# A change to a kernel

A Trainium2 kernel in raw Bass. Each change is traced through the code before it is run; then its result is given, and at the end why.

## The inputs

From the reference program:

~~~python
kernel_name = 'mk_vit_tower_d1_tok_img4096_r4_020dea'
~~~

The reference program's inputs, by name, type and shape:

~~~text
x: float32 [32, 64, 64, 2]
L0_tok_A_abslog: float32 [64, 64]
L0_tok_A_phase: float32 [64, 64]
L0_attn_wq: float32 [1024, 1024]
L0_attn_wk: float32 [1024, 1024]
L0_attn_wv: float32 [1024, 1024]
L0_attn_wo: float32 [1024, 1024]
L0_ffn_qweight: int32 [8, 1024, 32]
L0_ffn_lut4: float32 [1024, 16]
L0_ffn_lut8: float32 [1024, 256]
L0_ffn_bias: float32 [1024]
~~~

## The kernel

This version passes the check below. Parts that the changes do not touch are left out, as marked.

~~~python
from contextlib import ExitStack
import numpy as np
import concourse.bass as bass
import concourse.mybir as mybir
F32, F16, I32, U16 = mybir.dt.float32, mybir.dt.float16, mybir.dt.int32, mybir.dt.uint16
ALU, ACT, AX = mybir.AluOpType, mybir.ActivationFunctionType, mybir.AxisListType
P = 128
IMAGES, T, N = 32, 64, 64
L = 1024
TOKENS = IMAGES * T
TILES = TOKENS // P
IMGS = P // T
HEADS, HD = 32, 32
KT = L // P
HALF = 512
L1, L2, L3, L4 = 4, 256, 16, 16
HC = 4
STAGES = 4
CHUNKS = T // HC
PIECES = 4 * KT
# ... lines 21 to 27 left out
J = 74
# ... lines 29 to 33 left out
LUT = 16
# ... lines 35 to 37 left out
TERMS = LUT - 1
def shape_constants():
# ... lines 40 to 45 left out
    m = np.concatenate([16.0 * np.arange(L3), np.arange(L4), 256.0 * np.arange(L1), [1.0]])
    mults = np.broadcast_to(m, (P, JM)).astype(np.float32)
# ... lines 48 to 53 left out
def build(nc, a, out):
    ctx = ExitStack()
    with ctx:
# ... lines 57 to 60 left out
        h0_dram = nc.dram_tensor("h0_scratch", (L1, IMAGES, T, L2), F32, kind="Internal").ap()
        h1_dram = nc.dram_tensor("h1_scratch", (TILES, P, L), F32, kind="Internal").ap()
        wf_dram = nc.dram_tensor("wf_scratch", (P, 4 * 2, DQ_STEPS, P), F16, kind="Internal").ap()
        h0_rows = h0_dram.rearrange("a c h l -> a (c h) l").rearrange("a (n p) l -> n p a l", p=P)
        weights = sb("weights", [P, PIECES, 2, L], F16)
# ... lines 66 to 90 left out
        A = carver()
        w_stage = A(F32, STAGES, L)
        table = A(F32, T, J)
        abslog, phase = A(F32, T), A(F32, T)
        gr, gi, g_t1, g_t2, g_t3 = (A(F32, T) for _ in range(5))
        gp1, gp2, gp_t = (A(F32, T, L1) for _ in range(3))
        mults_s = A(F32, JM)
# ... lines 98 to 104 stand in the diff
        B = carver()
        scores = B(F32, 2, CH, T)
        o_n = B(F32, L)
        o_t = B(F16, 2, KT, P)
        p_t = B(F16, 2, CH, P)
        h_in = B(F32, L)
        x_t = B(F16, 2, KT, P)
        q_t, k_t = B(F16, 2, KT, P), B(F16, 2, KT, P)
# ... lines 113 to 118 left out
        dq_lut = B(F32, LUT)
        dq_w = B(F32, HALF)
        dq_term = B(F32, 2, HALF)
        dq_idx = B(U16, HALF)
        dq_mask = B(U16, 4, HALF)
        dq_planes = dq_mask[:, 3].bitcast(I32).rearrange("p (w a) -> p w a", w=WORDS)
# ... lines 125 to 135 left out
        xc_t = C(F16, 2, 2, KT, P)
        xn = C(F32, 2, L)
        wf = weights[:, 0:KT, :, :].rearrange("p k s o -> p (k s o)").rearrange("p (k s t o) -> p k s t o", k=4, s=2, t=DQ_STEPS)
        banks = [ctx.enter_context(nc.psum_tensor(f"bank{i}", [P, HALF], F32)) for i in range(8)]
# ... lines 140 to 146 stand in the diff
            "v_pe v_hi_ready v_lo_ready s_pe s_masked s_max s_sub s_exp pt_pe pt_hi pt_lo av_pe av_inv o_ready "
            "ot_pe ot_hi ot_lo wo_pe h1_ready res_loaded h1_stored zeros_ready "
            "dq_loaded lut_loaded lut_ready dq_step dqt_pe dqt_hi dqt_lo dq_stored "
            "wf_loaded wf_last_loaded eps_b eps_c carrier_ready bias_loaded hc_loaded_0 hc_loaded_1 hc_loaded_2 hc_loaded_3 cln_step cvar_ready crstd_ready cxn_ready cb_ready cxt_pe cxt_hi cxt_lo f_pe f_out out_stored_0 out_stored_1 out_stored_2 out_stored_3").split()}
# ... lines 151 to 161 left out
        def col(name):
            s, n = COLS[name]
            return slice(s, s + n)
        @block.sync
        def _(sp):
            for dst, name in ((abslog, "abslog_t"), (phase, "phase_t"), (mults_s, "c_mults")):
                sp.dma_start(dst, a[name]).then_inc(S["ab_loaded"], 16)
            for dst, name in ((ident[:], "c_ident"), (rot_c[:], "c_rot"), (mask[:], "c_mask"), (shifts[:], "c_shifts")):
                sp.dma_start(dst, a[name]).then_inc(S["const_loaded"], 16)
            def load_piece(m, slot, first=False):
                if not first:
                    sp.wait_ge(S["w_lo"], m - STAGES + 1)
                sp.dma_start(w_stage[:, slot], a["w_t"][m]).then_inc(S[f"w_loaded_{slot}"], 16)
            def load_pieces(m0, m1):
# ... lines 176 to 199 stand in the diff
            four_chunks(CHUNKS // STAGES - 1, last=True)
            for par in range(2):
                sp.wait_ge(S[f"h0_stored_{par}"], 16 * CHUNKS // 2)
            def load_h(t):
                sp.dma_start(h_in.rearrange("p (a l) -> p a l", a=L1), h0_rows[t]).then_inc(S["h_loaded"], 16)
# ... lines 205 to 212 left out
            def turn(t, more, more_ln):
# ... lines 214 to 216 left out
                if not (isinstance(t, int) and t == 0):
                    sp.wait_ge(S["dq_sum"], TERMS * t)
                sp.dma_start(dq_words, a["qwords"][t]).then_inc(S["dq_loaded"], 16)
                sp.dma_start(dq_lut, a["lut4_steps"][t]).then_inc(S["lut_loaded"], 16)
# ... lines 221 to 226 left out
                sp.dma_start(h_res.rearrange("p (a l) -> p a l", a=L1), h0_rows[t]).then_inc(S["res_loaded"], 16)
# ... lines 228 to 239 left out
            def prefetch_c():
                sp.wait_ge(S["v_pe"], 2 * TILES)
                sp.wait_ge(S["q_stacked"], 16 * 12 * TILES)
                sp.wait_ge(S["k_stacked"], 16 * 12 * TILES)
# ... lines 244 to 248 left out
                sp.wait_ge(S["av_pe"], NCH * TILES)
# ... lines 250 to 253 left out
            load_pieces(CHUNKS + STAGES, 3 * KT + KT // 2)
            stack(q_t, q3, (0, 1, 0), 0, S["q_stacked"], S["qt_hi"], S["qt_lo"])
            load_pieces(3 * KT + KT // 2, PIECES)
            stack(k_t, k3, (0, 0, 1), 0, S["k_stacked"], S["kt_hi"], S["kt_lo"])
            turn(0, True, True)
            with sp.Fori(1, TILES - 2) as t:
                turn(t, True, True)
            turn(TILES - 2, True, False)
            turn(TILES - 1, False, False)
            sp.wait_ge(S["h1_stored"], 16 * TILES)
# ... lines 264 to 278 left out
            for slot in range(SLOTS):
                sp.wait_ge(S[f"out_stored_{slot}"], 16 * TILES // SLOTS)
        @block.tensor
        def _(pe):
            def mix(g, par, first=False):
# ... lines 284 to 288 left out
                for h in range(HC):
                    o = banks[2 * par + h // 2][:, (h % 2) * L2:(h % 2 + 1) * L2]
                    nc.tensor.matmul(o, w_pow[:, par, h], q1_pow[:, par, h], start=True, stop=False)
                    last = nc.tensor.matmul(o, w_pow[:, par, h], q2_pow[:, par, h], start=False, stop=True)
                    if h % 2:
                        last.then_inc(S["mixed"], 1)
# ... lines 295 to 299 left out
            def transpose8(src, b0, b1, done):
                for k in range(KT):
                    last = nc.tensor.transpose((b0 if k < 4 else b1)[:, (k % 4) * P:(k % 4 + 1) * P],
                                               src[:, k * P:(k + 1) * P], ident[:])
                    if k % 4 == 3:
                        last.then_inc(done, 1)
            def product(bank, x, w, half, done, part=(0, KT)):
                for k in range(*part):
                    for n, (xp, wp) in enumerate(((0, 0), (0, 1), (1, 0))):
                        last = nc.tensor.matmul(bank[:, :], x[:, xp, k], w(k, wp, half), start=(k == 0 and n == 0),
                                                stop=(k == KT - 1 and n == 2))
                if part[1] == KT:
                    last.then_inc(done, 1)
            def w_of(mat):
                return lambda k, part, half: weights[:, mat * KT + k, part, half * HALF:(half + 1) * HALF]
            FRONT, BACK = (0, KT // 2), (KT // 2, KT)
# ... lines 316 to 320 left out
            def weight_transposes(t):
                pe.wait_ge(S["dq_sum"], TERMS * (t + 1))
                for k in range(4):
                    last = nc.tensor.transpose(out_bank[:, k * P:(k + 1) * P], dq_w[:, k * P:(k + 1) * P], ident[:])
                last.then_inc(S["dqt_pe"], 1)
            def body(t, att, qkv, ln):
                u = t + 1
                if qkv:
                    pe.wait_ge(S["xt_lo"], 2 * u + 2)
                    if att and not (isinstance(t, int) and t == 0):
# ... lines 331 to 335 left out
                def score_chunk(c):
                    for b in range(2):
                        if c:
                            pe.wait_ge(S["s_masked"], 16 * t + 4 * c - 2 + 2 * b)
                        for h in range(4):
                            head = c * CH + b * 4 + h
                            last = nc.tensor.matmul(M[b][:, h * P:(h + 1) * P], q3[0:96, head], k3[0:96, head],
                                                    start=True, stop=True)
                        last.then_inc(S["s_pe"], 1)
                def prob_transposes(c):
                    pe.wait_ge(S["s_exp"], 8 * t + 2 * c + 2)
                    for b in range(2):
                        if c:
                            pe.wait_ge(S["pt_lo"], 8 * t + 2 * c - 1 + b)
                        for h in range(4):
                            last = nc.tensor.transpose(M[2 + b][:, h * P:(h + 1) * P], probs[:, c % 2, b * 4 + h], ident[:])
                        last.then_inc(S["pt_pe"], 1)
                def values_chunk(c):
# ... lines 354 to 358 left out
                    for h in range(CH):
# ... lines 360 to 363 left out
                        last = nc.tensor.matmul(o, p_t[:, 1, h], v_hi[:, head], start=False, stop=True)
                    last.then_inc(S["av_pe"], 1)
                if att:
                    if not (isinstance(t, int) and t == 0):
                        pe.wait_ge(S["ot_lo"], 2 * t)
                    score_chunk(0)
                if qkv:
                    product(G[0], x_t, Q, 0, S["q_pe"], BACK)
                if att:
                    score_chunk(1)
                if qkv:
# ... lines 375 to 381 stand in the diff
                    product(G[1], x_t, Q, 1, S["q_pe"], BACK)
                    product(G[2], x_t, K, 0, S["k_pe"], FRONT)
                if att:
# ... lines 385 to 391 stand in the diff
                    if att:
                        pe.wait_ge(S["s_masked"], 16 * t + 16)
                    transpose8(rot, M[0], M[1], S["qt_pe"])
                    product(G[0], x_t, K, 1, S["k_pe"], FRONT)
                if att:
                    values_chunk(1)
                    prob_transposes(2)
                if qkv:
                    product(G[0], x_t, K, 1, S["k_pe"], BACK)
                    if not att:
                        pe.wait_ge(S["w_lo"], 3 * KT)
                    product(G[1], x_t, V, 0, S["v_pe"], FRONT)
                if att:
                    values_chunk(2)
                    prob_transposes(3)
                if qkv:
# ... lines 408 to 410 left out
                if qkv:
# ... lines 412 to 416 left out
                if att and not qkv:
# ... lines 418 to 420 left out
                if att:
                    pe.wait_ge(S["o_ready"], 4 * t + 4)
                    if qkv:
                        pe.wait_ge(S["qt_lo"], 2 * u + 2)
                    transpose8(o_n, M[0], M[1], S["ot_pe"])
                if qkv:
# ... lines 427 to 429 left out
                if att:
                    if isinstance(t, int) and t == 0:
                        pe.wait_ge(S["w_lo"], PIECES)
                    pe.wait_ge(S["ot_lo"], 2 * t + 2)
                    if qkv:
                        pe.wait_ge(S["v_lo_ready"], 2 * u + 1)
                    product(G[0], o_t, O, 0, S["wo_pe"])
                    if qkv:
                        weight_transposes(t)
                    product(G[1], o_t, O, 1, S["wo_pe"])
                    if not qkv:
                        weight_transposes(t)
            pe.wait_ge(S["xn_ready"], 1)
            pe.wait_ge(S["h0_copied"], 2 * CHUNKS)
            transpose8(h_in, M[2], M[3], S["xt_pe"])
            pe.wait_ge(S["xt_lo"], 2)
            pe.wait_ge(S["w_lo"], 2 * KT)
# ... lines 447 to 449 left out
            with pe.Fori(1, TILES - 2) as t:
                body(t, True, True, True)
            body(TILES - 2, True, True, False)
            body(TILES - 1, True, False, False)
# ... lines 454 to 460 left out
            def pair(g, first=False, last=False):
                for par in range(2):
# ... lines 463 to 466 left out
                    elif par:
                        pe.wait_ge(S["h1_ready"], 2 * TILES)
# ... lines 469 to 480 left out
        def _(act):
            act.wait_ge(S["logs_ready"], 1)
            nc.scalar.activation(powers, powers, ACT.Exp).then_inc(S["powers_ready"], 1)
            re, im, both = slice(0, N), slice(N, P), slice(0, P)
            def sine(name, rows, m, sign):
                nc.scalar.activation(table[rows, :, col(name)], turns[rows, :, m], ACT.Sin,
                                     scale=sign * UNDER_TWO_PI).then_inc(S["table_sin"], 1)
            def cosine(name, rows, m, sign):
                bias_at = half_pi[rows, 0:1] if sign > 0 else half_pi[rows, 1:2]
                nc.scalar.activation(table[rows, :, col(name)], turns_abs[rows, :, m], ACT.Sin, bias=bias_at,
                                     scale=-sign * UNDER_TWO_PI).then_inc(S["table_sin"], 1)
            act.wait_ge(S["turns_ready"], 1)
# ... lines 493 to 497 left out
            act.wait_ge(S["turns_ready"], 2)
# ... lines 499 to 506 left out
            def piece_hi(g, slot):
                act.wait_ge(S[f"w_loaded_{slot}"], 16 * (g + 1))
                nc.scalar.activation(weights[:, STAGES * g + slot, 0], w_stage[:, slot], ACT.Copy, scale=WS).then_inc(S["w_hi"], 1)
            def pieces_hi(m0, m1):
                for g in range(m0 // STAGES, m1 // STAGES):
                    for slot in range(STAGES):
                        piece_hi(g, slot)
            def four_chunks(g, first=False):
                for k in range(STAGES):
                    n, par = STAGES * g + k, k % 2
                    if k < STAGES - 1:
                        piece_hi(g, k + 1)
                    else:
                        piece_hi(g + 1, 0)
                    for b in range(2):
                        act.wait_ge(S["mixed"], 2 * n + b + 1)
                        if first and k < 2:
                            if b == 0:
                                act.wait_ge(S["table_ready"], 3)
                                act.wait_ge(S["x_ready"], 1)
                        else:
                            act.wait_ge(S[f"h0_stored_{par}"], 16 * (2 * g + k // 2))
                        nc.scalar.activation(h0_stage[:, par, 2 * b:2 * b + 2].rearrange("p h l -> p (h l)"),
                                             banks[2 * par + b][:, :], ACT.Copy).then_inc(S["h0_copied"], 1)
            piece_hi(0, 0)
            four_chunks(0, True)
            with act.Fori(1, CHUNKS // STAGES) as g:
                four_chunks(g)
# ... lines 535 to 547 left out
            def body(t, att, qkv, ln):
# ... lines 549 to 559 left out
                def p_hi(c):
                    for b in range(2):
                        act.wait_ge(S["pt_pe"], 8 * t + 2 * c + b + 1)
                        if b == 0:
                            act.wait_ge(S["av_pe"], 4 * t + c)
                        nc.scalar.activation(p_t[:, 0, 4 * b:4 * b + 4].rearrange("p k t -> p (k t)"), M[2 + b][:, :],
                                             ACT.Copy, scale=PS).then_inc(S["pt_hi"], 1)
                def dq_terms(v0, v1):
                    if v0 == 0:
                        act.wait_ge(S["lut_loaded"], 16 * t + 16)
                    for v in range(v0, v1):
                        act.wait_ge(S["dq_masked"], LUT * t + v + 1)
                        if v and not (isinstance(t, int) and TERMS * t + v <= 2):
                            act.wait_ge(S["dq_sum"], TERMS * t + max(v - 2, 0))
                        nc.scalar.activation(dq_term[:, v % 2] if v else dq_w, dq_mask[:, v % 4], ACT.Copy,
                                             scale=dq_lut[:, v:v + 1]).then_inc(S["dq_termed"], 1)
                def dq_hi():
                    act.wait_ge(S["dqt_pe"], t + 1)
                    act.wait_ge(S["dq_stored"], 16 * t)
                    nc.scalar.activation(dq_t[:, :, 0], out_bank[:, :].rearrange("p (k o) -> p k o", k=4), ACT.Copy,
# ... lines 580 to 587 stand in the diff
                    dq_terms(2, 4)
                    exps(3)
                    p_hi(2)
                    dq_terms(4, 6)
                    p_hi(3)
                    hi8(xc_t[:, 0], M[2], M[3], S["cxt_pe"], S["cxt_hi"], 0, XS)
# ... lines 594 to 600 stand in the diff
                    exps(0)
                if qkv:
                    act.wait_ge(S["kt_pe"], 2 * u)
                    if att:
                        act.wait_ge(S["h1_stored"], 16 * t)
                    scale_half(u, 0, G[0], S["q_pe"], S["q_scaled"])
                if att:
                    p_hi(0)
                    exps(1)
                    dq_terms(0, 2)
                if qkv:
                    scale_half(u, 1, G[1], S["q_pe"], S["q_scaled"])
                if att:
                    p_hi(1)
                    dq_terms(2, 4)
                    exps(2)
                    exps(3)
                    dq_terms(4, 6)
                if qkv:
                    act.wait_ge(S["q_stacked"], 16 * 12 * u)
                    hi8(q_t, M[0], M[1], S["qt_pe"], S["qt_hi"], 2 * u, 1.0)
                    if not att:
                        pieces_hi(3 * KT, 3 * KT + KT // 2)
                    scale_half(u, 0, G[2], S["k_pe"], S["k_scaled"])
                if att:
                    dq_terms(6, 8)
                    p_hi(2)
                if qkv:
                    scale_half(u, 1, G[0], S["k_pe"], S["k_scaled"])
                if att:
                    p_hi(3)
                    dq_terms(8, 12)
                if qkv:
# ... lines 634 to 640 stand in the diff
                    dq_terms(12, 14)
                    act.wait_ge(S["wo_pe"], 2 * t)
                    hi8(o_t, M[0], M[1], S["ot_pe"], S["ot_hi"], 2 * t, 1.0)
                    dq_terms(14, 16)
                if qkv:
# ... lines 646 to 649 left out
                    dq_hi()
            act.wait_ge(S["const_loaded"], 64)
            hi8(x_t, M[2], M[3], S["xt_pe"], S["xt_hi"], 0, XS)
            for m in range(2 * KT + 1, 3 * KT):
# ... lines 654 to 659 stand in the diff
            body(TILES - 2, True, True, False)
            body(TILES - 1, True, False, False)
            def c_turn(t, par):
                act.wait_ge(S["f_pe"], 2 * t - 2) if not (isinstance(t, int) and t < 2) else None
                hi8(xc_t[:, par], M[0], M[1], S["cxt_pe"], S["cxt_hi"], 2 * t, XS)
            c_turn(1, 1)
            with act.Fori(1, TILES // 2) as g:
# ... lines 667 to 669 left out
        def _(dve):
            V = nc.vector
            st = Step(dve, S["table_step"])
# ... lines 673 to 678 left out
            dve.wait_ge(S["ab_loaded"], 48)
            ph_k, u_turn = g_t1, g_t2
            st.link(V.tensor_scalar(ph_k, phase, 1.0 / TWO_PI, MAGIC, ALU.mult, ALU.add))
            st.link(V.tensor_scalar(ph_k, ph_k, MAGIC, None, ALU.subtract))
            st.link(V.scalar_tensor_tensor(phase, ph_k, -TWO_PI, phase, ALU.mult, ALU.add))
            st.link(V.tensor_scalar(u_turn, phase, 1.0 / TWO_PI, None, ALU.mult))
            full = [P, T, JM]
            st.link(V.tensor_tensor(turns, u_turn.unsqueeze(2).broadcast_to(full), mults_s.unsqueeze(1).broadcast_to(full), ALU.mult))
            st.link(V.tensor_scalar(turns_abs, turns, MAGIC, MAGIC, ALU.add, ALU.subtract))
            V.tensor_tensor(turns, turns, turns_abs, ALU.subtract).then_inc(S["turns_ready"], 1)
            dve.wait_ge(S["turns_ready"], 1)
            V.scalar_tensor_tensor(turns_abs, turns, -1.0, turns, ALU.mult, ALU.max).then_inc(S["turns_ready"], 1)
            st.link(V.tensor_tensor(g_t1, abslog, abslog, ALU.mult))
            st.link(V.tensor_tensor(g_t3, phase, phase, ALU.mult))
            st.link(V.tensor_tensor(g_t1, g_t1, g_t3, ALU.add))
            st.link(V.reciprocal(g_t1, g_t1))
            def times_powers(first, n, m):
                shape = [P, T, 2, n]
                v = table[:, :, first:first + 2 * n].rearrange("p t (two n) -> p t two n", two=2)
                V.tensor_tensor(v, v, powers[:, :, m].unsqueeze(2).broadcast_to(shape), ALU.mult).then_inc(S["table_ready"], 1)
            dve.wait_ge(S["powers_ready"], 1)
            dve.wait_ge(S["table_sin"], 8)
            times_powers(COLS["ar"][0], 1, AC)
            times_powers(COLS["p1"][0], L1, PC)
            ar, ai = table[:, :, col("ar")], table[:, :, col("ai")]
            a3 = lambda x: x.unsqueeze(2)
            dve.wait_ge(S["table_ready"], 2)
            st.link(V.tensor_scalar(ar, ar, 1.0, None, ALU.subtract))
            V.tensor_tensor(a3(gr), ar, a3(abslog), ALU.mult).then_inc(S["table_step"], 1)
            V.tensor_tensor(a3(g_t2), ai, a3(phase), ALU.mult).then_inc(S["table_step"], 1)
            V.tensor_tensor(a3(gi), ai, a3(abslog), ALU.mult).then_inc(S["table_step"], 1)
            st.n += 3
            st.link(V.tensor_tensor(a3(g_t3), ar, a3(phase), ALU.mult))
            V.tensor_tensor(gr, gr, g_t2, ALU.add).then_inc(S["table_step"], 1)
            st.n += 1
            st.link(V.tensor_tensor(gi, gi, g_t3, ALU.subtract))
            V.scalar_tensor_tensor(gr, gr, 2.0, g_t1, ALU.mult, ALU.mult).then_inc(S["table_step"], 1)
            st.n += 1
            st.link(V.scalar_tensor_tensor(gi, gi, 2.0, g_t1, ALU.mult, ALU.mult))
            s4 = [P, T, L1]
            p1, p2 = table[:, :, col("p1")], table[:, :, col("p2")]
            gr4, gi4 = a3(gr).broadcast_to(s4), a3(gi).broadcast_to(s4)
            st.link(V.tensor_tensor(gp1, p1, gr4, ALU.mult))
            st.link(V.tensor_tensor(gp_t, p2, gi4, ALU.mult))
            st.link(V.tensor_tensor(gp1, gp1, gp_t, ALU.add))
            st.link(V.tensor_tensor(gp2, p2, gr4, ALU.mult))
            st.link(V.tensor_tensor(gp_t, p1, gi4, ALU.mult))
            V.tensor_tensor(gp2, gp2, gp_t, ALU.subtract).then_inc(S["gp_ready"], 1)
            dve.wait_ge(S["table_sin"], 13)
            times_powers(COLS["y1"][0], L4, YC)
            dve.wait_ge(S["gp_ready"], 1)
            dve.wait_ge(S["table_ready"], 3)
            dve.wait_ge(S["x_ready"], 1)
            def piece_lo(m, slot):
                dve.wait_ge(S["w_hi"], m + 1)
                V.scalar_tensor_tensor(weights[:, m, 1], w_stage[:, slot], WS, weights[:, m, 0], ALU.mult,
                                       ALU.subtract).then_inc(S["w_lo"], 1)
            def pieces_lo(m0, m1):
                for m in range(m0, m1):
                    piece_lo(m, m % STAGES)
            def four_chunks(g, first=False):
                for k in range(STAGES):
                    n, par = STAGES * g + k, k % 2
                    hs = bass.ds(n * HC, HC)
# ... lines 743 to 751 stand in the diff
                                    table[:, hs, col("y1")].unsqueeze(2).broadcast_to(sq), ALU.mult).then_inc(S["q1_ready"], 1)
                    dve.wait_ge(S["wt_mult"], n + 1)
                    dve.wait_ge(S["w_mult"], n + 1)
                    V.tensor_tensor(w_pow[:, par], w_pow[:, par], w_tmp[:, par], ALU.add).then_inc(S["w_ready"], 1)
                    piece_lo(n, k)
            four_chunks(0, True)
            with dve.Fori(1, CHUNKS // STAGES) as g:
                four_chunks(g)
            def lo8(dst, b0, b1, ready, done, count, scale):
                for b, bank in enumerate((b0, b1)):
                    dve.wait_ge(ready, count + b + 1)
                    V.scalar_tensor_tensor(dst[:, 1, 4 * b:4 * b + 4].rearrange("p k t -> p (k t)"), bank[:, :], scale,
                                           dst[:, 0, 4 * b:4 * b + 4].rearrange("p k t -> p (k t)"), ALU.mult,
# ... lines 765 to 773 left out
            def norm_b(t):
                dve.wait_ge(S["rstd_ready"], t + 1)
                V.tensor_scalar(h_in, h_in, mv[:, 0:1], rstd[:, 1:2], ALU.subtract, ALU.mult).then_inc(S["xn_ready"], 1)
            def rotate_half(u, half, bank, ready, done):
# ... lines 778 to 780 left out
                V.scalar_tensor_tensor(o[:, 0], b[:, 1], rot_c[:, 2:3], o[:, 0], ALU.mult, ALU.add).then_inc(done, 1)
                V.scalar_tensor_tensor(o[:, 1], b[:, 0], rot_c[:, 1:2], o[:, 1], ALU.mult, ALU.add).then_inc(done, 1)
            def values_half(u, half, bank):
                dve.wait_ge(S["v_hi_ready"], 2 * u + half + 1)
                hs = slice(16 * half, 16 * half + 16)
                V.scalar_tensor_tensor(v_lo[:, hs, 0:HD], bank[:, :].rearrange("p (h d) -> p h d", d=HD), XS / (XS * WS),
                                       v_hi[:, hs, 0:HD], ALU.mult, ALU.subtract).then_inc(S["v_lo_ready"], 1)
            def stats_c(t, g, slot):
                norm_stats(hc[:, slot], statc, mvc, t, (S[f"hc_loaded_{slot}"], 16 * g + 16), S["cln_step"], S["cvar_ready"])
            def norm_c(t, slot, first=False):
                if not first:
                    dve.wait_ge(S["cxt_pe"], 2 * t - 2)
                dve.wait_ge(S["crstd_ready"], t + 1)
                V.tensor_scalar(xn[:, slot % 2], hc[:, slot], mvc[:, 0:1], rstdc[:, 1:2], ALU.subtract,
                                ALU.mult).then_inc(S["cxn_ready"], 1)
            def bias_c(t, slot):
                dve.wait_ge(S["cxn_ready"], t + 1)
                V.tensor_tensor(hc[:, slot], hc[:, slot], bias, ALU.add).then_inc(S["cb_ready"], 1)
            DQ = PLANES + 7
            def body(t, att, qkv, ln):
                u = t + 1
                dq = Step(dve, S["dq_step"], DQ, t)
                def masked(c):
                    for b in range(2):
                        dve.wait_ge(S["s_pe"], 8 * t + 2 * c + b + 1)
                        if b == 0:
                            dve.wait_ge(S["s_exp"], 8 * t + 2 * c - 2 if c >= 2 else 8 * t)
                        for i in range(IMGS):
                            r = slice(i * T, i * T + T)
                            src = M[b][r, :].rearrange("p (h s) -> p h s", h=4)[:, :, i * T:i * T + T]
                            V.tensor_tensor(scores[r, c % 2, 4 * b:4 * b + 4], src, mask[r, :].unsqueeze(1).broadcast_to([T, 4, T]),
                                            ALU.add).then_inc(S["s_masked"], 1)
                    dve.wait_ge(S["s_masked"], 16 * t + 4 * c + 4)
                    V.reduce_max(mx[:, c % 2], scores[:, c % 2], AX.X).then_inc(S["s_max"], 1)
                def p_lo(c):
                    for b in range(2):
                        dve.wait_ge(S["pt_hi"], 8 * t + 2 * c + b + 1)
                        V.scalar_tensor_tensor(p_t[:, 1, 4 * b:4 * b + 4].rearrange("p k t -> p (k t)"), M[2 + b][:, :], PS,
                                               p_t[:, 0, 4 * b:4 * b + 4].rearrange("p k t -> p (k t)"), ALU.mult,
                                               ALU.subtract).then_inc(S["pt_lo"], 1)
                def normalise(c):
                    dve.wait_ge(S["av_pe"], 4 * t + c + 1)
                    o = out_bank[:, 0:CH * VW].rearrange("p (h d) -> p h d", d=VW)
                    V.reciprocal(inv.unsqueeze(2), o[:, :, HD:VW]).then_inc(S["av_inv"], 1)
# ... lines 825 to 827 left out
                    V.tensor_tensor(o_n[:, c * CH * HD:(c + 1) * CH * HD].rearrange("p (h d) -> p h d", d=HD), o[:, :, 0:HD],
                                    inv.unsqueeze(2).broadcast_to([P, CH, HD]), ALU.mult).then_inc(S["o_ready"], 1)
                def dq_index():
                    dve.wait_ge(S["dq_loaded"], 16 * t + 16)
                    dve.wait_ge(S["dqt_pe"], t)
                    dve.wait_ge(S["dq_termed"], LUT * t)
                    d4 = dq_planes.rearrange("p w (a k) -> p w a k", a=PLANES)
                    s4 = [P, WORDS, 4]
                    for pl in range(PLANES):
                        V.tensor_tensor(d4[:, :, pl], dq_words[:, pl].unsqueeze(2).broadcast_to(s4),
                                        shifts[:, 4 * pl:4 * pl + 4].unsqueeze(1).broadcast_to(s4),
# ... lines 839 to 842 left out
                def dq_nibbles():
                    full = [P, WORDS, PLANES * 4]
                    dq.link(V.tensor_tensor(dq_planes, dq_planes, shifts[:, 16:32].unsqueeze(1).broadcast_to(full),
# ... lines 846 to 850 left out
                    codes = dq_w.bitcast(I32)
                    dq.link(V.tensor_tensor(codes.rearrange("p (w m k) -> p w m k", m=8, k=4),
                                            d4[:, :, 0].unsqueeze(2).broadcast_to(full),
                                            shifts[:, 32:40].unsqueeze(1).unsqueeze(3).broadcast_to(full),
# ... lines 855 to 865 stand in the diff
                                           ALU.mult, ALU.subtract).then_inc(S["dqt_lo"], 1)
                def residual(half):
                    dve.wait_ge(S["wo_pe"], 2 * t + half + 1)
                    r = h_res[:, half * HALF:(half + 1) * HALF]
# ... lines 870 to 881 stand in the diff
                    stats_c(0, 0, 0)
                    normalise(1)
                    dq_masks(4, 8)
                    p_lo(2)
                    norm_c(0, 0, first=True)
                    normalise(2)
# ... lines 888 to 896 stand in the diff
                    residual(0)
                    residual(1)
                    dq_lo()
                    return
                if att:
                    masked(0)
                    dq_index()
                    masked(1)
                if qkv:
                    rotate_half(u, 0, G[0], S["q_scaled"], S["q_rotated"])
                if att:
                    dq_nibbles()
                    dq_masks(0, 4)
                    p_lo(0)
                    masked(2)
                if qkv:
                    rotate_half(u, 1, G[1], S["q_scaled"], S["q_rotated"])
                if att:
                    normalise(0)
                    masked(3)
                    p_lo(1)
                if ln:
                    norm_stats_b(t + 2)
                if att:
                    dq_masks(4, 8)
                if qkv:
                    lo8(q_t, M[0], M[1], S["qt_hi"], S["qt_lo"], 2 * u, 1.0)
                    if not att:
                        pieces_lo(3 * KT, 3 * KT + KT // 2)
                    rotate_half(u, 0, G[2], S["k_scaled"], S["k_rotated"])
                if att:
                    normalise(1)
                    p_lo(2)
                if ln:
                    norm_b(t + 2)
                if att:
                    dq_masks(8, 12)
                if qkv:
                    rotate_half(u, 1, G[0], S["k_scaled"], S["k_rotated"])
                if att:
                    normalise(2)
                    p_lo(3)
                    normalise(3)
# ... lines 940 to 947 stand in the diff
                if qkv:
                    values_half(u, 1, G[2])
                if ln:
                    lo8(x_t, M[2], M[3], S["xt_hi"], S["xt_lo"], 2 * t + 4, XS)
# ... lines 952 to 956 left out
            dve.wait_ge(S["const_loaded"], 64)
            norm_stats_b(0)
            norm_b(0)
            lo8(x_t, M[2], M[3], S["xt_hi"], S["xt_lo"], 0, XS)
            pieces_lo(2 * KT, 3 * KT)
            norm_stats_b(1)
# ... lines 963 to 968 stand in the diff
            body(TILES - 2, True, True, False)
            body(TILES - 1, True, False, False)
            def sum_half(t, slot, half):
                if half == 0:
# ... lines 973 to 976 left out
                V.scalar_tensor_tensor(r, bank[:, :], 1.0 / (XS * WS), r, ALU.mult, ALU.add).then_inc(S["f_out"], 1)
            stats_c(1, 0, 1)
            norm_c(1, 1, first=True)
            bias_c(1, 1)
            def four(g, last=False):
                for slot in range(SLOTS):
                    t = SLOTS * g + slot
                    sum_half(t, slot, 0)
                    if not last or slot < SLOTS - 1:
                        lo8(xc_t[:, 1 - slot % 2], M[0], M[1], S["cxt_hi"], S["cxt_lo"], 2 * t + 2, XS)
                    if not last or slot < SLOTS - 2:
# ... lines 988 to 991 left out
            with dve.Fori(0, TILES // SLOTS - 1) as g:
                four(g)
            four(TILES // SLOTS - 1, last=True)
        @block.gpsimd
        def _(pool):
            Gp = nc.gpsimd
            full = [P, T, JM]
            pool.wait_ge(S["ab_loaded"], 48)
            Gp.tensor_tensor(powers, abslog.unsqueeze(2).broadcast_to(full), mults_s.unsqueeze(1).broadcast_to(full),
                             ALU.mult).then_inc(S["logs_ready"], 1)
            shape = [P, T, 2, L3]
            x12 = table[:, :, 0:2 * L3].rearrange("p t (two n) -> p t two n", two=2)
            pool.wait_ge(S["powers_ready"], 1)
            pool.wait_ge(S["table_sin"], 9)
            Gp.tensor_tensor(x12, x12, powers[:, :, XC].unsqueeze(2).broadcast_to(shape), ALU.mult).then_inc(S["x_ready"], 1)
# ... lines 1007 to 1032 stand in the diff
                pool.wait_ge(step, t + 1)
                Gp.tensor_tensor(r[:, 1:2], r[:, 0:1], minus_half[:], ALU.pow).then_inc(done, 1)
            eps_b, eps_c = S["eps_b"], S["eps_c"]
            def body(t, att, ln):
                def dq_adds(v0, v1):
                    for v in range(v0, v1):
                        pool.wait_ge(S["dq_termed"], LUT * t + v + 1)
                        if v > 1:
                            pool.wait_ge(S["dq_sum"], TERMS * t + v - 1)
                        Gp.tensor_tensor(dq_w, dq_w, dq_term[:, v % 2], ALU.add).then_inc(S["dq_sum"], 1)
                def less_max(c):
                    pool.wait_ge(S["s_max"], 4 * t + c + 1)
                    Gp.tensor_tensor(scores[:, c % 2], scores[:, c % 2], mx[:, c % 2].unsqueeze(2).broadcast_to([P, CH, T]),
                                     ALU.subtract).then_inc(S["s_sub"], 1)
                if att:
                    less_max(0)
                    less_max(1)
                    dq_adds(1, 2)
                    less_max(2)
                    dq_adds(2, 4)
                    less_max(3)
                if ln:
                    inv_std(t + 2, S["var_ready"], mv, rstd, S["rstd_ready"], eps_b)
# ... lines 1056 to 1062 stand in the diff
            pool.wait_ge(S["w_ready"], CHUNKS)
            Gp.memset(v_hi[:, :, HD:VW], 1.0)
            Gp.memset(v_lo[:, :, HD:VW], 0.0)
            Gp.memset(probs, 0.0).then_inc(S["zeros_ready"], 1)
            inv_std(1, S["var_ready"], mv, rstd, S["rstd_ready"], eps_b)
            body(0, True, True)
            with pool.Fori(1, TILES - 2) as t:
                body(t, True, True)
            body(TILES - 2, True, False)
            body(TILES - 1, True, False)
            with pool.Fori(1, TILES) as t:
                inv_std(t, S["cvar_ready"], mvc, rstdc, S["crstd_ready"], eps_c)
def kernel(x, L0_tok_A_abslog, L0_tok_A_phase, L0_attn_wq, L0_attn_wk, L0_attn_wv, L0_attn_wo, L0_ffn_qweight,
# ... lines 1076 to 1080 left out
    arrays = {
        "c_t": lay(np.tile(np.asarray(x).transpose(2, 1, 3, 0).reshape(N, CHUNKS, HC, 2, IMAGES).transpose(1, 0, 2, 3, 4),
# ... lines 1083 to 1085 left out
        "w_t": lay(np.stack([np.asarray(w).T.reshape(KT, P, L) for w in (L0_attn_wq, L0_attn_wk, L0_attn_wv, L0_attn_wo)])
                   .reshape(PIECES, P, L)),
        "qwords": lay(np.asarray(L0_ffn_qweight)[0:PLANES].reshape(PLANES, L // P, P, 2, WORDS).transpose(1, 3, 2, 0, 4)
                      .reshape(DQ_STEPS, P, PLANES, WORDS)),
        "lut4_steps": lay(np.repeat(np.asarray(L0_ffn_lut4).reshape(L // P, P, LUT), 2, axis=0)),
        "bias_rows": lay(np.broadcast_to(np.asarray(L0_ffn_bias)[None, :], (P, L))),
# ... lines 1092 to 1095 left out
    out = nc.dram_tensor("out_h", (TILES, P, L), F32, kind="ExternalOutput").ap()
    build(nc, aps, out)
    r = run_bass_kernel_spmd(nc, [{"in_" + n: v for n, v in arrays.items()}], core_ids=[0])
    return r.results[0]["out_h"].reshape(IMAGES, T, L)
~~~

## The check

Each version is built for the chip and then run in the instruction-level simulator with its race detector on. The run must end, and the outputs must be finite and agree with the reference within bounds. A version can fail by a data race, a semaphore race, a deadlock, NaN or inf, wrong values, a read of memory that it has not written, or a refusal by the build. The simulator fills memory that was never written with NaN and refuses most reads of bytes that still belong to an earlier tile.

## Change 1, to the kernel above

~~~diff
--- before.py
+++ after.py
@@ -98,7 +98,7 @@
         q1_pow, q2_pow = A(F32, 2, HC, L2), A(F32, 2, HC, L2)
         w_pow, w_tmp = A(F32, 2, HC, L1 * IMAGES), A(F32, 2, HC, L1 * IMAGES)
         h0_stage = A(F32, 2, HC, L2)
-        c_in = A(F32, 2, HC, 2, IMAGES)
+        c_in = A(F32, STAGES, HC, 2, IMAGES)
         A2 = carver()
         A2(F32, STAGES * L + T * J + 7 * T + 3 * T * L1 + JM)
         turns, turns_abs, powers = (A2(F32, T, JM) for _ in range(3))
@@ -140,7 +140,7 @@
         G, M = banks[0:3], banks[3:7]
         out_bank = banks[7]
         S = {n: sem(n) for n in (
-            "const_loaded ab_loaded c_loaded_0 c_loaded_1 w_loaded_0 w_loaded_1 w_loaded_2 w_loaded_3 table_step turns_ready table_sin logs_ready powers_ready table_ready x_ready gp_ready "
+            "const_loaded ab_loaded c_loaded_0 c_loaded_1 c_loaded_2 c_loaded_3 w_loaded_0 w_loaded_1 w_loaded_2 w_loaded_3 table_step turns_ready table_sin logs_ready powers_ready table_ready x_ready gp_ready "
             "q1_ready q2_ready w_mult wt_mult w_ready mixed h0_copied h0_stored_0 h0_stored_1 w_hi w_lo "
             "h_loaded dq_masked dq_termed dq_sum ln_step var_ready rstd_ready xn_ready xt_pe xt_hi xt_lo "
             "q_pe q_scaled q_rotated qt_pe qt_hi qt_lo q_stacked k_pe k_scaled k_rotated kt_pe kt_hi kt_lo k_stacked "
@@ -176,24 +176,24 @@
                 with sp.Fori(m0 // STAGES, m1 // STAGES) as g:
                     for slot in range(STAGES):
                         load_piece(STAGES * g + slot, slot)
-            def load_c_chunk(n, par, first=False):
+            def load_c_chunk(n, slot, first=False):
                 if not first:
-                    sp.wait_ge(S["w_ready"], n - 1)
-                sp.dma_start(c_in[:, par], a["c_t"][n]).then_inc(S[f"c_loaded_{par}"], 16)
+                    sp.wait_ge(S["w_ready"], n - STAGES + 1)
+                sp.dma_start(c_in[:, slot], a["c_t"][n]).then_inc(S[f"c_loaded_{slot}"], 16)
             def mixer_store(n, par):
                 sp.wait_ge(S["h0_copied"], 2 * n + 2)
                 sp.dma_start(h0_dram[:, :, bass.ds(n * HC, HC)].rearrange("a c h l -> (a c) h l"),
                              h0_stage[:, par]).then_inc(S[f"h0_stored_{par}"], 16)
-            for n in range(2):
+            for n in range(STAGES):
                 load_c_chunk(n, n, True)
             for m in range(STAGES):
                 load_piece(m, m, True)
             def four_chunks(g, last=False):
                 for k in range(STAGES):
                     n = STAGES * g + k
+                    if not last:
+                        load_c_chunk(n + STAGES, k)
                     load_piece(n + STAGES, k)
-                    if not last or k < 2:
-                        load_c_chunk(n + 2, k % 2)
                     mixer_store(n, k % 2)
             with sp.Fori(0, CHUNKS // STAGES - 1) as g:
                 four_chunks(g)
@@ -375,7 +375,11 @@
                     if att:
                         pe.wait_ge(S["h1_ready"], 2 * t)
                     product(G[1], x_t, Q, 1, S["q_pe"], FRONT)
-                if att:
+                if att and not qkv:
+                    score_chunk(2)
+                    prob_transposes(0)
+                    score_chunk(3)
+                elif att:
                     prob_transposes(0)
                     score_chunk(2)
                 if qkv:
@@ -385,7 +389,8 @@
                     pe.wait_ge(S["dqt_lo"], t)
                     values_chunk(0)
                     prob_transposes(1)
-                    score_chunk(3)
+                    if qkv:
+                        score_chunk(3)
                 if qkv:
                     product(G[2], x_t, K, 0, S["k_pe"], BACK)
                     pe.wait_ge(S["q_rotated"], 4 * u + 4)
@@ -580,8 +585,8 @@
                                          scale=WS).then_inc(S["dqt_hi"], 1)
                 if not qkv:
                     exps(0)
+                    p_hi(0)
                     exps(1)
-                    p_hi(0)
                     dq_terms(0, 2)
                     exps(2)
                     p_hi(1)
@@ -594,7 +599,6 @@
                     dq_terms(6, 8)
                     act.wait_ge(S["wo_pe"], 2 * t)
                     hi8(o_t, M[0], M[1], S["ot_pe"], S["ot_hi"], 2 * t, 1.0)
-                    dq_terms(8, 16)
                     dq_hi()
                     return
                 if att:
@@ -634,7 +638,6 @@
                     act.wait_ge(S["k_stacked"], 16 * 12 * u)
                     hi8(k_t, M[2], M[3], S["kt_pe"], S["kt_hi"], 2 * u, 1.0)
                     if not att:
-                        pieces_hi(3 * KT + KT // 2, PIECES)
                         act.wait_ge(S["zeros_ready"], 1)
                     values_half(u, 0, G[1])
                 if att:
@@ -654,6 +657,7 @@
                 piece_hi(m // STAGES, m % STAGES)
             body(-1, False, True, False)
             hi8(x_t, M[2], M[3], S["xt_pe"], S["xt_hi"], 2, XS)
+            pieces_hi(3 * KT + KT // 2, PIECES)
             body(0, True, True, True)
             with act.Fori(1, TILES - 2) as t:
                 body(t, True, True, True)
@@ -743,9 +747,9 @@
                     sq, sw = [P, HC, L3, L4], [P, HC, L1, IMAGES]
                     if not (first and k < 2):
                         dve.wait_ge(S["mixed"], 2 * (n - 1))
-                    dve.wait_ge(S[f"c_loaded_{par}"], 16 * (2 * g + k // 2 + 1))
+                    dve.wait_ge(S[f"c_loaded_{k}"], 16 * (g + 1))
                     w4 = w_pow[:, par].rearrange("p h (a b) -> p h a b", b=IMAGES)
-                    V.tensor_tensor(w4, c_in[:, par, :, 0].unsqueeze(2).broadcast_to(sw), gp1[:, hs].unsqueeze(3).broadcast_to(sw),
+                    V.tensor_tensor(w4, c_in[:, k, :, 0].unsqueeze(2).broadcast_to(sw), gp1[:, hs].unsqueeze(3).broadcast_to(sw),
                                     ALU.mult).then_inc(S["w_mult"], 1)
                     V.tensor_tensor(q1_pow[:, par].rearrange("p h (a b) -> p h a b", b=L4),
                                     table[:, hs, col("x1")].unsqueeze(3).broadcast_to(sq),
@@ -855,11 +859,19 @@
                                             ALU.logical_shift_right))
                     dq.link(V.tensor_scalar(codes, codes, 15, None, ALU.bitwise_and))
                     dq.link(V.tensor_copy(dq_idx, codes))
-                def dq_masks(v0, v1):
-                    if v0:
+                def dq_masks(v0, v1, wait=True):
+                    if v0 and wait:
                         dve.wait_ge(S["dq_termed"], LUT * t + v0)
                     for v in range(v0, v1):
                         V.tensor_scalar(dq_mask[:, v % 4], dq_idx, float(v), None, ALU.is_equal).then_inc(S["dq_masked"], 1)
+                def dq_rest(v0, v1):
+                    dve.wait_ge(S["dq_sum"], TERMS * t + v0 - 1)
+                    dq_masks(v0, v1, wait=False)
+                    for v in range(v0, v1):
+                        dve.wait_ge(S["dq_masked"], LUT * t + v + 1)
+                        dve.wait_ge(S["dq_sum"], TERMS * t + v - 1)
+                        V.scalar_tensor_tensor(dq_w, dq_mask[:, v % 4], dq_lut[:, v:v + 1], dq_w, ALU.mult,
+                                               ALU.add).then_inc(S["dq_sum"], 1)
                 def dq_lo():
                     dve.wait_ge(S["dqt_hi"], t + 1)
                     V.scalar_tensor_tensor(dq_t[:, :, 1], out_bank[:, :].rearrange("p (k o) -> p k o", k=4), WS, dq_t[:, :, 0],
@@ -870,12 +882,12 @@
                     V.scalar_tensor_tensor(r, (G[0], G[1])[half][:, :], 1.0 / (XS * WS), r, ALU.mult, ALU.add).then_inc(S["h1_ready"], 1)
                 if not qkv:
                     masked(0)
+                    masked(1)
                     dq_index()
-                    masked(1)
+                    masked(2)
+                    p_lo(0)
                     dq_nibbles()
                     dq_masks(0, 4)
-                    masked(2)
-                    p_lo(0)
                     masked(3)
                     normalise(0)
                     p_lo(1)
@@ -888,9 +900,10 @@
                     p_lo(3)
                     normalise(3)
                     lo8(xc_t[:, 0], M[2], M[3], S["cxt_hi"], S["cxt_lo"], 0, XS)
-                    dq_masks(8, 12)
                     lo8(o_t, M[0], M[1], S["ot_hi"], S["ot_lo"], 2 * t, 1.0)
-                    dq_masks(12, 16)
+                    dve.wait_ge(S["lut_loaded"], 16 * t + 16)
+                    dq_rest(8, 12)
+                    dq_rest(12, 16)
                     dve.wait_ge(S["bias_loaded"], 16)
                     bias_c(0, 0)
                     dve.wait_ge(S["res_loaded"], 16 * t + 16)
@@ -940,8 +953,6 @@
                     dq_masks(12, 16)
                 if qkv:
                     lo8(k_t, M[2], M[3], S["kt_hi"], S["kt_lo"], 2 * u, 1.0)
-                    if not att:
-                        pieces_lo(3 * KT + KT // 2, PIECES)
                     values_half(u, 0, G[1])
                 if att:
                     lo8(o_t, M[0], M[1], S["ot_hi"], S["ot_lo"], 2 * t, 1.0)
@@ -963,6 +974,8 @@
             norm_b(1)
             body(-1, False, True, False)
             lo8(x_t, M[2], M[3], S["xt_hi"], S["xt_lo"], 2, XS)
+            pieces_lo(3 * KT + KT // 2, PIECES)
+            dve.wait_ge(S["w_lo"], PIECES)
             body(0, True, True, True)
             with dve.Fori(1, TILES - 2) as t:
                 body(t, True, True, True)
@@ -1007,26 +1020,25 @@
             pool.wait_ge(S["gp_ready"], 1)
             pool.wait_ge(S["table_ready"], 3)
             pool.wait_ge(S["x_ready"], 1)
-            def chunk(g, par, first=False):
-                n = 2 * g + par
-                hs = bass.ds(n * HC, HC)
-                sq, sw = [P, HC, L3, L4], [P, HC, L1, IMAGES]
-                pool.wait_ge(S[f"c_loaded_{par}"], 16 * (g + 1))
-                if not first:
-                    pool.wait_ge(S["w_ready"], n - 1)
-                Gp.tensor_tensor(w_tmp[:, par].rearrange("p h (a b) -> p h a b", b=IMAGES),
-                                 c_in[:, par, :, 1].unsqueeze(2).broadcast_to(sw),
-                                 gp2[:, hs].unsqueeze(3).broadcast_to(sw), ALU.mult).then_inc(S["wt_mult"], 1)
-                if not first:
-                    pool.wait_ge(S["mixed"], 2 * (n - 1))
-                Gp.tensor_tensor(q2_pow[:, par].rearrange("p h (a b) -> p h a b", b=L4),
-                                 table[:, hs, col("x2")].unsqueeze(3).broadcast_to(sq),
-                                 table[:, hs, col("y2")].unsqueeze(2).broadcast_to(sq), ALU.mult).then_inc(S["q2_ready"], 1)
-            chunk(0, 0, True)
-            chunk(0, 1, True)
-            with pool.Fori(1, CHUNKS // 2) as g:
-                chunk(g, 0)
-                chunk(g, 1)
+            def four_chunks(g, first=False):
+                for k in range(STAGES):
+                    n, par = STAGES * g + k, k % 2
+                    hs = bass.ds(n * HC, HC)
+                    sq, sw = [P, HC, L3, L4], [P, HC, L1, IMAGES]
+                    pool.wait_ge(S[f"c_loaded_{k}"], 16 * (g + 1))
+                    if not (first and k < 2):
+                        pool.wait_ge(S["w_ready"], n - 1)
+                    Gp.tensor_tensor(w_tmp[:, par].rearrange("p h (a b) -> p h a b", b=IMAGES),
+                                     c_in[:, k, :, 1].unsqueeze(2).broadcast_to(sw),
+                                     gp2[:, hs].unsqueeze(3).broadcast_to(sw), ALU.mult).then_inc(S["wt_mult"], 1)
+                    if not (first and k < 2):
+                        pool.wait_ge(S["mixed"], 2 * (n - 1))
+                    Gp.tensor_tensor(q2_pow[:, par].rearrange("p h (a b) -> p h a b", b=L4),
+                                     table[:, hs, col("x2")].unsqueeze(3).broadcast_to(sq),
+                                     table[:, hs, col("y2")].unsqueeze(2).broadcast_to(sq), ALU.mult).then_inc(S["q2_ready"], 1)
+            four_chunks(0, True)
+            with pool.Fori(1, CHUNKS // STAGES) as g:
+                four_chunks(g)
             def inv_std(t, var, mean_var, r, done, step=None):
                 pool.wait_ge(var, t + 1)
                 Gp.tensor_tensor(r[:, 0:1], mean_var[:, 1:2], eps[:], ALU.add).then_inc(step, 1)
@@ -1056,7 +1068,7 @@
                 elif isinstance(t, int) and t == TILES - 1:
                     inv_std(0, S["cvar_ready"], mvc, rstdc, S["crstd_ready"], eps_c)
                 if att:
-                    dq_adds(4, LUT)
+                    dq_adds(4, LUT // 2 if isinstance(t, int) and t == TILES - 1 else LUT)
             inv_std(0, S["var_ready"], mv, rstd, S["rstd_ready"], eps_b)
             for par in range(2):
                 pool.wait_ge(S[f"h0_stored_{par}"], 16 * CHUNKS // 2)
~~~

### Trace

**Step 1, hunks in order.**
- `c_in` grows from 2 to `STAGES` = 4 slots, in carver A.
- Semaphores `c_loaded_2` and `c_loaded_3` are added.
- SP loads c four chunks ahead, waits on `w_ready` and skips c loads in the last group.
- PE, last tile: `score_chunk(2)` moves before `prob_transposes(0)` and `score_chunk(3)` after it (banks M[0..3]).
- ACT, last tile: `p_hi(0)` goes before `exps(1)`, and `dq_terms(8, 16)` is removed.
- ACT: `pieces_hi` for pieces 28..31 moves out of `body(-1)`.
- DVE: the c slot is indexed by `k`; `dq_rest` is new; the last tile is reordered; `pieces_lo` for 28..31 moves and gains a wait.
- Pool: chunk pairs become `four_chunks`, and the last tile's `dq_adds` stops at 8.

**Step 2, placement of c_in.** Do the early loads of slots 2 and 3 land on `turns`, `turns_abs` or `powers`? A2 starts where `q1_pow` starts: 4096+4736+448+768+37 = 10085 floats. Its three tables take 3·64·37 = 7104 floats. `q1_pow`/`q2_pow` take 4096, `w_pow`/`w_tmp` 2048 and `h0_stage` 2048, so `c_in` begins 8192 floats past that start, above 7104. The new end is 9216. No early overlap. The growth is 2 KiB; the arena size is in lines left out, so the total cannot be formed.

**Step 3, c loads.** Slot reuse: the load of n+4 waits `w_ready >= n + 1`. DVE increments `w_ready` for chunk n only after waits `wt_mult >= n+1` and `w_mult >= n+1`, so both readers of that slot are finished.
- g=0, k=0: chunk 4 goes to slot 0 after `w_ready` 1.
- g=1, k=2: n=6, chunk 10 goes to slot 2 after `w_ready` 7.
- g=2, k=3: n=11, chunk 15 goes to slot 3 after 12.

Each slot receives 4 loads, 64 in all; DVE and Pool at g=3 wait 16·4 = 64. Only one load per semaphore is in flight, which meets the Trainium skill's DMA page rule of one semaphore per in-flight slot.

**Step 4, can SP block the mixer?** At step n SP waits for DVE chunk n before storing chunk n. DVE chunk n needs `mixed` 2(n-1), that is mixes up to n-2. ACT's copy of n-2 needs the store of n-4, already issued. The preceding `piece_lo(n-1)` needs ACT's `piece_hi(n-1)`, which ACT performs before the copies of n-2, with its load issued at SP step n-5 or initially. No cycle.

**Step 5, Pool four_chunks.** For n=0 and 1 there are no waits; n=2 waits `w_ready >= 1` and `mixed >= 2`. These match the double buffers of `w_tmp` and `q2_pow`. `Fori(1, 4)` covers n = 4..15. Closed.

**Step 6, pieces 28..31.** B is a fresh carver; if it starts at A's base, `scores`, `o_n`, `o_t` and `p_t` fill floats 0..4096, exactly `w_stage`. Can attention writes of tile 0 hit unread weights? DVE issues `pieces_lo(28, 32)`, then `dve.wait_ge(S["w_lo"], PIECES)`, before `masked(0)` writes `scores`. Pool's `less_max` follows `s_max`, ACT's `p_hi` follows transposes of the exponentials, and `o_n`/`o_t` come later still. Each `piece_lo` waits `w_hi`, so ACT's reads are finished too. That wait closes it.

Does anything in `body(-1)` need them? V is pieces 16..23, and PE waits `w_lo` 3·KT = 24. Only O uses 24..31, behind `pe.wait_ge(S["w_lo"], PIECES)` at t=0. SP's loads of 28..31 wait `w_lo` 25..28, from `pieces_lo(24, 28)` still inside `body(-1)`. ACT and DVE reach the moved calls after `x_t` of tile 1, which needs none of them. No hang.

**Step 7, last tile start, t=15.** s_pe/s_masked bases are 120/240; `s_exp` base 120.
- PE: scores 0, 1, then score 2 needs `s_masked` 246 and 248. DVE does `masked(0)`, `masked(1)` first: met.
- PE `prob_transposes(0)` needs `s_exp` 122, from ACT `exps(0)`.
- ACT `p_hi(0)` needs `pt_pe` 121, 122; nothing upstream needs `exps(1)`.
- DVE `masked(2)` needs score 2 and `s_exp` 122, then `p_lo(0)` needs `p_hi(0)`: met.
- PE score 3 needs `s_masked` 250 and 252, from `masked(2)`, which stands before any DVE wait on later PE work.

**Step 8, does Pool close a circle?** Pool's `dq_adds(1, 2)` precedes `less_max(2)`. It needs `dq_termed` 242, from ACT `dq_terms(0, 2)` after `exps(1)`, which needs `less_max(1)`, already done. Those terms need masks 0 and 1, from DVE after `p_lo(0)` and `dq_nibbles`. None waits for `less_max(2)`. Then `exps(2)`, `p_hi(1)`, `dq_terms(2, 4)`, `dq_adds(2, 4)`, `less_max(3)`, `exps(3)` follow in that order. DVE `masked(3)` needs `s_exp` 124, from `exps(1)`.

`stats_c` after `p_lo(1)` feeds `inv_std(0)`, which precedes `dq_adds(4, 8)`; `norm_c` needs only that `inv_std`. ACT `dq_terms(6, 8)` needs `dq_sum` 229 and 230, from Pool's adds 4 and 5. Acyclic over the printed lines.

**Step 9, bank order.** Score 2 overwrites M[0]/M[1] only after the `masked(1)` reads; `prob_transposes(1)` waits `pt_lo` 121/122 before M[2]/M[3]. DVE reads M[2]/M[3] after `pt_hi`, so ACT and DVE do not meet in one bank. `masked(2)` reuses `scores` slot 0 and `mx` slot 0 after exponentials 0. Ordered.

**Step 10, dq_rest.** `dq_sum` base is 225. Pool adds v=1..7: 232. DVE first waits 225+7 = 232, so its increments start after all Pool's; no earlier wait (ACT's top is 230) can be met by a DVE increment.

Are mask slots 0..3 free? Pool's add 7 waited `dq_termed` 248, so ACT's terms 0..7 are complete. DVE then writes masks 8..11. At v=8 it waits `dq_masked` 249 and `dq_sum` 232; at v=11, 252 and 235. `dq_rest(12, 16)` waits 236, after the v=11 read. v=15 waits `dq_masked` 256 and `dq_sum` 239, and leaves 240 = `TERMS * (t + 1)`, which PE waits for.

The Vector page of the Trainium skill says the pipeline flush does not make a same-engine read-after-write safe; here every such pair, mask and `dq_w`, has a semaphore.

**Step 11, operands and values.** `dq_lut[:, v:v + 1]` is an fp32 [P,1] scalar guarded by `lut_loaded` 256; the mask is U16 in SBUF and `dq_w` fp32, legal for VectorE. A 0/1 mask times the LUT value plus the sum, in index order, equals the former value. `dq_term` is simply unused for 8..15.

**Step 12, tail.** PE waits `ot_lo` 32 for the O products; DVE does `lo8(o_t)` before `dq_rest`, and ACT does `hi8(o_t)` after only terms 6 and 7. `weight_transposes` then frees `dq_hi`; DVE's residuals need `wo_pe`, already reachable; `dq_lo` is last. `dq_termed` now ends at 248: the printed waits ask 16·t plus at most 4 on DVE and plus 8 on Pool. SP's prefetch lines are partly left out and cannot be checked for a larger count.

**Step 13, forecast.** No fault found in the printed lines. The riskiest new access is DVE's update of `dq_w` after Pool's, closed by `dve.wait_ge(S["dq_sum"], TERMS * t + v0 - 1)`. Remaining risk: unseen waits on `dq_termed`, and arena space. The forecast is a pass.

Verdict before the run: it passes the check (chance of passing: 86 in 100).

### Result

The version passed the check.

## Why change 1 passed

A near version failed with a data race:

~~~text
RaceCondition: Single-core race (core 0)
WRITE(s_work) without proper synchronization with prior op READ(s_work) which is DVE instruction #140, but this WRITE is only synchronized with DVE instructions through #139.
Prior Instruction I-4063 : DVE TensorScalarPtr wait:S[w_hi]>=29 out=[dt.float16@s_weights_set+58368:[[65536, 128], [1, 1024]]] in=[dt.float32@s_work_set:[[20150, 128], [1, 1024]], 64, dt.float16@s_weights_set+57344:[[65536, 128], [1, 1024]]] op0=AluOpType.mult reverse0=False op1=AluOpType.subtract reverse1=False apply_transpose=False is_tensor_scalar_addr=False is_scalar_tensor_tensor=True is_tensor_tensor_scan=False negate_second_output=False  update:S[w_lo]++1
[cut]
~~~

From that version to this one:

~~~diff
--- before.py
+++ after.py
@@ -976,4 +976,5 @@
             lo8(x_t, M[2], M[3], S["xt_hi"], S["xt_lo"], 2, XS)
             pieces_lo(3 * KT + KT // 2, PIECES)
+            dve.wait_ge(S["w_lo"], PIECES)
             body(0, True, True, True)
             with dve.Fori(1, TILES - 2) as t:
~~~

The easiest place to break was the move of `pieces_lo(3 * KT + KT // 2, PIECES)` to the point just before `body(0, True, True, True)`. Pieces 28 to 31 read `w_stage`, and tile 0 soon writes attention buffers carved over the same work buffer: `scores`, `o_n`, `o_t` and `p_t` take the first 4096 floats if both carvers start at its base. `dve.wait_ge(S["w_lo"], PIECES)` makes DVE wait for its own 32 increments, so all four reads are complete before `masked(0)` writes `scores`.

The near version lacks only that line. Its message names the read: I-4063, waiting `S[w_hi]>=29`, with weights at 57344 = 28·2·1024 and output at 58368, which is `piece_lo` for piece 28, reading 1024 floats at the start of `s_work`. The write was ordered with DVE only through #139, one short of this read, #140. The writer is cut from the message; it is likely `masked(0)` writing `scores`.

If that writer is on DVE, the message gives this rule: program order on DVE, or a wait that an earlier DVE instruction satisfies, does not order a later write after that read. The Trainium skill states the same-engine danger only for a read after a write, so the near version's effect on a chip is not run and stays open.

The trace in hindsight. The forecast was right, and step 6 decided it: it asked about writes over unread `w_stage` and closed the doubt with the line the near version lacks. One step has false words. Step 5 says "For n=0 and 1 there are no waits"; `pool.wait_ge(S[f"c_loaded_{k}"], 16 * (g + 1))` stands there, value 16. Only the `w_ready` and `mixed` waits are skipped, so its conclusion holds.

Step 2 left the arena total open. The message's row of 20150 floats holds the 10085 + 9216 = 19301 of carver A. Step 6 assumed B starts at A's base; the message supports an overlap there. Step 12 left SP's prefetch lines unread; the run ended, so no wait there asks for more than is counted.

To carry over. When reads of a staging buffer are moved next to code that reuses its bytes, check that the first reusing write stands behind a wait on a count that cannot be reached before the last moved read is complete, even on the same engine, where an explicit drain serves too.
